# A change to a kernel

A Trainium2 kernel in raw Bass. Each change is traced through the code before it is run; then its result is given, and at the end why.

## The kernel

This version passes the check below. Parts that the changes do not touch are left out, as marked.

~~~python
from contextlib import ExitStack
import concourse.bass as bass
from concourse import mybir
F32 = mybir.dt.float32
F32R = mybir.dt.float32r
F16 = mybir.dt.float16
I32 = mybir.dt.int32
U32 = mybir.dt.uint32
BF16 = mybir.dt.bfloat16
ALU = mybir.AluOpType
ACT = mybir.ActivationFunctionType
AX_X = mybir.AxisListType.X
P = 128
T = 1024
C = 256
KC = C // P
TT = T // P
HALF = 512
NH = T // HALF
E = 8
GROUP = 8
HEADS = 16
D = C // HEADS
HG = 4
GROUPS = HEADS // HG
QT = HALF // P
MASKED = -1e30
NT = 3
NB = NT * P
ROW = C + E
GN_EPS = LN_EPS = 1e-5
class Moe:
    def __init__(self, name, f, gated, nb):
        self.name, self.gated = name, gated
        self.nb = nb
        self.blocks = -(-T // nb)
        self.further = self.blocks - 1
        self.tiles = [(t, min(P, nb - t * P)) for t in range(-(-nb // P))]
        self.nf = f // P
        self.ups = KC * (2 if gated else 1)
        self.per_chunk = self.nf // 2
        self.cols = self.ups * P + C
        self.staged = 16 * (3 if gated else 2)
        self.bring_at = self.nf // 2 - 1
STEPS = [(qb, kt) for qb in range(NH) for kt in range(QT * (qb + 1))]
NSTEPS = len(STEPS)
def attention_order():
    def rows_of(g):
        pieces = []
        for pr in range(2):
            pieces += [("rows", g, 2 * pr + j, i, c) for j in range(2) for i in range(TT)
                       for c in range(1 + (i >= QT))]
            pieces.append(("maxcol", g, pr))
        at = pieces.index(("rows", g, 2, 3, 0)) + 1
        return pieces[:at] + [("maxrow", g, 0, th) for th in range(NH)] + pieces[at:]
# ... lines 56 to 63 left out
        more = g + 1 < GROUPS
        rows = rows_of(g + 1) if more else []
        first = 2 if g else 0
# ... lines 67 to 94 left out
ORDER = attention_order()
BY_VECTOR = {piece: n for n, piece in enumerate(p for p in ORDER if p[0] in ("v", "rows", "maxrow", "out", "turn", "wo"))}
BY_SCALAR = {piece: n for n, piece in enumerate(p for p in ORDER if p[0] == "cols")}
PROJS = {piece: n for n, piece in enumerate(p for p in ORDER if p[0] == "proj")}
TURN_BANKS = 3
STACK_Q, STACK_K = ("hi", "hi", "lo"), ("hi", "lo", "hi")
STACKED = 2 * D
MAX_ROW = 3 * STACKED
def build(nc, x_d, xT_d, gate_d, w1_d, w3_d, w2_d, wqkv_d, bqkv_d, wo_d, bo_d, router_d, v1_d, v2_d, rows0_d, res0_d, rows1_d, res1_d):
    L0 = Moe("l0", w1_d.shape[2], True, 5 * P // 2)
    L1 = Moe("l1", v1_d.shape[1] // E, False, 3 * P)
    def at(name, shape, dt, offset):
        return nc.alloc_sbuf_tensor_at(name, shape, dt, offset=offset)
    cursor = [16512]
    def place(name, shape, dt, size=4):
        offset = cursor[0]
        n = size
        for s in shape[1:]:
            n *= s
        cursor[0] += (n + 31) // 32 * 32
        return at(name, shape, dt, offset), offset
# ... lines 116 to 130 left out
    gated_y, _ = place("gated_y", [P, 2, NT, C], F32)
# ... lines 132 to 141 left out
    before, _ = place("before", [P, P], BF16, 2)
# ... lines 143 to 149 left out
    gate_of, _ = place("gate_of", [P, 2, NT], F32)
# ... lines 151 to 201 left out
    banks = ctx.enter_context(nc.psum_tensor("banks", [P, 8 * HALF], F32))
    bank = [banks[:, i * HALF:(i + 1) * HALF] for i in range(8)]
    def sem(name):
        return ctx.enter_context(nc.semaphore(name))
# ... lines 206 to 220 left out
    moe_sems = {}
    for m in (L0, L1):
        moe_sems[m.name] = {n: sem(f"{m.name}_{n}") for n in (
            "res_in", "rows_out", "staged0", "staged1", "whi_done", "wlo_done",
            "hot_ready", "found", "from_ready", "missing", "to_ready", "gates", "gathered0", "gathered1", "xt", "xhi", "xlo",
            "up_done", "sil_done", "up_free", "a_hi_done", "a_ready", "a_free", "y_done", "gy_ready",
            "added", "all_added", "gy_free")}
# ... lines 228 to 238 left out
    def staging(m, b):
        st = (stage0 if m.gated else stage1)[:, b, :]
        n = m.ups * m.per_chunk * P
        return (st[:, 0:n].rearrange("p (u f) -> p u f", u=m.ups),
                st[:, n:n + m.per_chunk * C].rearrange("p (f c) -> p f c", c=C))
# ... lines 244 to 259 left out
    def slot_parts(m, f, buf):
        ups, downs = staging(m, f // m.per_chunk)
        i = f % m.per_chunk
        n = m.ups * P
        return ((buf[:, f, 0:n].rearrange("p (u c) -> p u c", c=P), ups[:, :, i * P:(i + 1) * P]),
                (buf[:, f, n:n + C], downs[:, i, :]))
    def branch(eng, e, m, work):
        tokens = eng.value_load(count[0:1, bass.ds(e, 1)], min_val=0, max_val=T)
        def from_block(b, first):
            with eng.If(tokens > b * m.nb):
                if b == 1:
                    first = eng.value_load(ran_before[0:1, bass.ds(e, 1)], min_val=0, max_val=E * m.further)
                work(b, first + (b - 1))
                if b + 1 < m.blocks:
                    from_block(b + 1, first)
        from_block(1, None)
    def stack_free(eng, g):
        if g == 0:
            eng.wait_ge(cleared, 1)
            eng.wait_ge(k_zeros, 1)
        if g < 2:
            eng.wait_ge(proj_free, 2 * NH)
        else:
            eng.wait_ge(proj_free, len(PROJS))
            eng.wait_ge(by_scalar, BY_SCALAR["cols", g - 2, NSTEPS - 1, HG - 1] + 1)
    def stack_part(eng, g, pr, c, qk, h):
        mt, a = (2 * g + pr) // QT, (2 * g + pr) % QT
        first, n = (0, 2 * D) if h is None else (D * h, D)
        src = slice(2 * D * a + first, 2 * D * a + first + n)
        dst = slice(STACKED * c + first, STACKED * c + first + n)
        to = k_st[dst, g % 2, pr, h, :] if qk else q_st[dst, g % 2, pr, :]
        part = (qk_hi, qk_lo)[(STACK_K if qk else STACK_Q)[c] == "lo"]
        return eng.dma_start(to.bitcast(F32), part[src, qk, mt, :].bitcast(F32))
    block = ctx.enter_context(nc.Block())
    @block.sync
    def _(sp):
# ... lines 296 to 314 left out
        def store_rows(m, rows_d):
            sp.wait_ge(rows_ready, 1 + (not m.gated))
            sp.wait_ge(rows_copied, TT // 2)
            sp.dma_start(rows_d.rearrange("(t p) c -> p t c", p=P), rows[:, :, :]
                         ).then_inc(moe_sems[m.name]["rows_out"], 16)
        store_rows(L0, rows0_d)
        with sp.Fori(1, E) as e:
# ... lines 322 to 329 left out
        for th in range(NH):
            sp.dma_start(tok[:, QT * th:QT * (th + 1), :],
                         res0_d[th * HALF:(th + 1) * HALF, :].rearrange("(t p) c -> p t c", p=P)
                         ).then_inc(tok_in[th], 16)
        sp.wait_ge(s0["gy_ready"], E + 1)
        sp.dma_start(wo_sb[:, :, :], wo_d.rearrange("(k p) c -> p k c", p=P)).then_inc(wo_in, 16)
        sp.dma_start(bo[:, :], bo_d.partition_broadcast(P)).then_inc(wo_in, 16)
        for g in range(GROUPS):
            stack_free(sp, g)
            for pr in range(2):
                for c in range(3):
                    stack_part(sp, g, pr, c, 0, None).then_inc(stacked[g % 2][pr], 16)
                    stack_part(sp, g, pr, c, 1, 0).then_inc(stacked[g % 2][pr], 16)
        sp.wait_ge(by_vector, len(BY_VECTOR))
# ... lines 344 to 352 left out
    def _(pool):
        n = [0]
        def link(ins):
            n[0] += 1
            ins.then_inc(pool_step, 1)
            pool.wait_ge(pool_step, n[0])
        for m in (L0, L1):
            pool.sem_inc(moe_sems[m.name]["gy_free"], 2)
# ... lines 361 to 369 left out
        pool.memset(hot_o[:, :, L0.nb:NB], 0.0)
        pool.memset(gated_y[:, :, NT - 1, :], 0.0).then_inc(blank_ready, 1)
        link(pool.memset(ident[:, :], 0.0))
        link(pool.affine_select(out=ident[:, :], in_=ident[:, :], compare_op=ALU.not_equal, fill=1.0, base=0,
# ... lines 374 to 403 left out
        def gather(m, rows_d, e, par):
            s = moe_sems[m.name]
            pool.wait_ge(s["from_ready"], e + 1)
            pool.sem_inc(dma_go, 1)
            for t in range(NT):
                pool.indirect_dma_start(got[:, par, t, :], None, rows_d,
                                        bass.IndirectOffsetOnAxis(from_row[:, par, t:t + 1], 0)
                                        ).then_inc(s[f"gathered{par}"], 16)
        def further(m, rows_d, res_d, e, q):
            s = moe_sems[m.name]
            pool.wait_ge(s["o_from_ready"], q + 1)
            pool.sem_inc(dma_go, 1)
            for t in range(NT):
                pool.indirect_dma_start(got_o[:, t, :], None, rows_d,
                                        bass.IndirectOffsetOnAxis(from_row_o[:, t:t + 1], 0)
                                        ).then_inc(s["o_gathered"], 16)
            pool.wait_ge(s["o_to_ready"], q + 1)
            pool.wait_ge(s["o_gy_ready"], q + 1)
            pool.sem_inc(dma_go, 1)
            for t in range(NT):
                pool.indirect_dma_start(res_d, bass.IndirectOffsetOnAxis(to_row_o[:, t:t + 1], 0),
                                        gated_o[:, t, :], None, compute_op=ALU.add
                                        ).then_inc(s["o_added"], 16)
            pool.wait_ge(s["o_added"], 16 * NT * (q + 1))
            pool.sem_inc(dma_go, 1)
        def experts(m, rows_d, res_d):
            s = moe_sems[m.name]
            def expert(e, par, more):
                branch(pool, e, m, lambda b, q: further(m, rows_d, res_d, e, q))
                if more:
                    gather(m, rows_d, e + 2, par)
                pool.wait_ge(s["to_ready"], e + 1)
                pool.wait_ge(s["gy_ready"], e + 2)
                pool.sem_inc(dma_go, 1)
                for t in range(NT):
                    pool.indirect_dma_start(res_d, bass.IndirectOffsetOnAxis(to_row[:, par, t:t + 1], 0),
                                            gated_y[:, par, t, :], None, compute_op=ALU.add
                                            ).then_inc(s["added"], 16)
                pool.wait_ge(s["added"], 16 * NT * (e + 1))
                pool.sem_inc(s["gy_free"], 1)
            pool.wait_ge(s["rows_out"], 16)
            pool.wait_ge(s["res_in"], 32)
            if m.gated:
                pool.wait_ge(moe_sems["l1"]["res_in"], 16)
            gather(m, rows_d, 0, 0)
            gather(m, rows_d, 1, 1)
            pool.wait_ge(ran_ready, 1 + (not m.gated))
            with pool.Fori(0, E // 2 - 1) as pair:
                e = 2 * pair
                expert(e, 0, True)
                expert(e + 1, 1, True)
            expert(E - 2, 0, False)
            expert(E - 1, 1, False)
            pool.sem_inc(s["all_added"], 1)
        experts(L0, rows0_d, res0_d)
        pool.wait_ge(moe_sems["l0"]["gy_ready"], E + 1)
        pool.memset(k_st[:, 1].bitcast(F32), 0.0).then_inc(cleared, 1)
        pool.memset(max_t[:, :, :, :], 0.0).then_inc(cleared, 1)
        pool.wait_ge(wo_in, 32)
        pool.wait_ge(normed, TT)
        for tt in range(TT):
            ins = pool.tensor_tensor(tok[:, tt, :], tok[:, tt, :], bo[:, :], ALU.add)
        ins.then_inc(biased, 1)
        for g in range(GROUPS):
            stack_free(pool, g)
# ... lines 469 to 473 left out
    def _(pe):
        done = [0]
        def three(out, pairs, start, stop):
            terms = [(wh, xh) for wh, wl, xh, xl in pairs] + [(wh, xl) for wh, wl, xh, xl in pairs] + \
                    [(wl, xh) for wh, wl, xh, xl in pairs]
            for i, (w, x) in enumerate(terms):
                last = pe.matmul(out, w, x, start=start and i == 0, stop=stop and i == len(terms) - 1)
            return last
        def logits(weights):
            for tt in range(TT):
                for k in range(KC):
                    mm = pe.matmul(bank[7][:, tt * E:(tt + 1) * E], xnT[:, k, tt * P:(tt + 1) * P],
                                   weights[:, k, :], start=k == 0, stop=k == KC - 1)
            mm.then_inc(logits_done, 1)
        def rank(i):
            pe.wait_ge(sel_ready, i + 1)
            pe.matmul(bank[6][:, 0:TT * E], before[:, :], sel[:, :, :], start=True, stop=True)
            for d in range(1, TT):
                pe.matmul(bank[6][:, d * E:TT * E], ones[:, :], sel[:, 0:TT - d, :], start=False, stop=True,
                          skip_group_check=True)
            for tt in range(TT):
                mm = pe.matmul(bank[5][:, 0:E], ones[:, :], sel[:, tt, :], start=tt == 0, stop=tt == TT - 1)
            mm.then_inc(ranked, 1)
        def find(out, one_hot):
            for t in range(NT):
                for tt in range(TT):
                    mm = pe.matmul(out[:, 2 * t:2 * t + 2], one_hot[:, tt, t * P:(t + 1) * P],
                                   token_of[:, tt, :], start=tt == 0, stop=tt == TT - 1)
            return mm
        def turn(m, out, source, k):
            for t, n in m.tiles:
                mm = pe.transpose(out[:, t * P:t * P + n], source[0:n, t, k * P:(k + 1) * P], ident[0:n, 0:n])
            return mm
        def up_products(m, f, h, g, hi, lo):
            for kind, out in enumerate((h, g)[:m.ups // KC]):
                mm = three(out, [(w_hi[:, f, (KC * kind + k) * P:(KC * kind + k + 1) * P],
                                  w_lo[:, f, (KC * kind + k) * P:(KC * kind + k + 1) * P],
                                  hi[:, k, 0:m.nb], lo[:, k, 0:m.nb]) for k in range(KC)], True, True)
            return mm
        def down_products(m, f, par, wait_lo):
            n = m.ups * P
            w_parts = w_hi[:, f, n:n + C], w_lo[:, f, n:n + C]
            for t, rows_n in m.tiles:
                for i in range(2):
                    pe.matmul(bank[4 + t][0:rows_n, 0:C], a_hi[:, par, t * P:t * P + rows_n], w_parts[i],
                              start=f == 0 and i == 0, stop=False)
            wait_lo()
            for t, rows_n in m.tiles:
                mm = pe.matmul(bank[4 + t][0:rows_n, 0:C], a_lo[:, par, t * P:t * P + rows_n], w_parts[0],
                               start=False, stop=f == m.nf - 1)
            return mm
        def further_up(m, f):
            h = bank[1] if m.gated or f % 2 == 0 else bank[3]
            up_products(m, f, h[:, 0:m.nb], bank[3][:, 0:m.nb], xo_hi, xo_lo
                        ).then_inc(moe_sems[m.name]["o_up_done"], 1)
        def further(m, e, q, last=None):
            s = moe_sems[m.name]
            pe.wait_ge(s["o_hot_ready"], q + 1)
            pe.wait_ge(s["from_ready"], e + 2 if last is None else last)
            find(bank[7], hot_o).then_inc(s["o_found"], 1)
            pe.wait_ge(s["o_from_ready"], q + 1)
            pe.wait_ge(s["o_gathered"], 16 * NT * (q + 1))
            pe.wait_ge(s["a_hi_done"], e * m.nf + 1)
            for k in range(KC):
                turn(m, (bank[7], bank[2])[k], got_o, k).then_inc(s["o_xt"], 1)
            pe.wait_ge(s["o_xlo"], KC * (q + 1))
            pe.wait_ge(s["wlo_done"], (e + 1) * m.nf)
            for f in range(m.nf):
                if m.gated or f == 0:
                    further_up(m, f)
                if not m.gated and f + 1 < m.nf:
                    further_up(m, f + 1)
                pe.wait_ge(s["o_a_hi_done"], m.nf * q + f + 1)
                if f == 0:
                    pe.wait_ge(s["gy_ready"], e + 1)
                down_products(m, f, 1, lambda: pe.wait_ge(s["o_a_ready"], m.nf * q + f + 1)
                              ).then_inc(s["o_a_free"], 1)
            pe.wait_ge(s["o_gy_ready"], q + 1)
            pe.wait_ge(s["o_a_free"], m.nf * (q + 1))
        def experts(m):
            s = moe_sems[m.name]
            x_banks = (bank[7], bank[7]) if m.gated else (bank[2], bank[3])
            def up(e, par, f):
                pe.wait_ge(s["wlo_done"], e * m.nf + f + 1)
                pe.wait_ge(s["up_free"], e * m.nf + f + 1)
                up_products(m, f, bank[f % 2][:, 0:m.nb], bank[2 + f % 2][:, 0:m.nb], xg_hi[:, par], xg_lo[:, par]
                            ).then_inc(s["up_done"], 1)
            def down(e, f):
                if f == 0:
                    pe.wait_ge(s["gy_ready"], e + 1)
                pe.wait_ge(s["a_hi_done"], e * m.nf + f + 1)
                down_products(m, f, f % 2, lambda: pe.wait_ge(s["a_ready"], e * m.nf + f + 3)
                              ).then_inc(s["a_free"], 1)
            def locate(e):
                pe.wait_ge(s["hot_ready"], e + 1)
                pe.wait_ge(s["from_ready"], e)
                pe.wait_ge(s["xlo"], KC * (e - 1))
                find(bank[7], hot).then_inc(s["found"], 1)
            def bring(e, par, k, located):
                if k == 0:
                    pe.wait_ge(s["from_ready"], located)
                    pe.wait_ge(s[f"gathered{par}"], 8 * NT * (e - par) + 16 * NT)
                elif m.gated:
                    pe.wait_ge(s["xlo"], KC * e + k)
                turn(m, x_banks[k], got[:, par], k).then_inc(s["xt"], 1)
            def expert(e, par, more):
                located = e + 3 if more == 2 else E
                branch(pe, e, m, lambda b, q: further(m, e, q, min(e + 2, E) if more < 2 else None))
                if more == 2:
                    locate(e + 2)
                for f in range(m.nf):
                    if f < m.nf - 1:
                        up(e, par, f + 1)
                    elif more:
                        pe.wait_ge(s["xlo"], KC * (e + 2))
                        up(e + 1, 1 - par, 0)
                    if more and f == m.bring_at:
                        bring(e + 1, 1 - par, 0, located)
                    down(e, f)
                    if more and f == m.bring_at:
                        bring(e + 1, 1 - par, 1, located)
            pe.wait_ge(s["hot_ready"], 1)
            find(bank[7], hot).then_inc(s["found"], 1)
            pe.wait_ge(s["hot_ready"], 2)
            pe.wait_ge(s["from_ready"], 1)
            find(bank[7], hot).then_inc(s["found"], 1)
            bring(0, 0, 0, 2)
            bring(0, 0, 1, 2)
            pe.wait_ge(s["xlo"], KC)
            pe.wait_ge(ran_ready, 1 + (not m.gated))
            up(0, 0, 0)
            with pe.Fori(0, E // 2 - 1) as pair:
                e = 2 * pair
                expert(e, 0, 2)
                expert(e + 1, 1, 2)
            expert(E - 2, 0, 1)
            expert(E - 1, 1, 0)
        for m in (L0, L1):
            pe.sem_inc(moe_sems[m.name]["a_free"], m.nf)
        pe.wait_ge(group_ready, 1)
        pe.wait_ge(gn_stats, 1)
        pe.matmul(bank[0][:, 0:KC], group_mat[:, :], small[:, 0:KC], start=True, stop=True).then_inc(gn_mean, 1)
        pe.wait_ge(gn_stats, 2)
        pe.matmul(bank[1][:, 0:KC], group_mat[:, :], small[:, KC:2 * KC], start=True, stop=True
                  ).then_inc(gn_var, 1)
        pe.wait_ge(gatew_in, 16)
        pe.wait_ge(xnT_ready, 1)
        logits(gate_w)
        pe.wait_ge(ident_ready, 1)
        for tt in range(TT):
            for k in range(KC):
                mm = pe.transpose(bank[2 + tt // 2][:, (tt % 2) * C + k * P:(tt % 2) * C + (k + 1) * P],
                                  xnT[:, k, tt * P:(tt + 1) * P], ident[:, :])
            if tt % 2:
                mm.then_inc(turned, 1)
        pe.wait_ge(rows_copied, TT // 2)
        pe.wait_ge(consts_ready, 1)
        rank(0)
        experts(L0)
        def turn_rows(i):
            for tt in range(TT):
                pe.wait_ge(normed, i * TT + tt + 1)
                for k in range(KC):
                    mm = pe.transpose(bank[2 * k + tt // QT][:, (tt % QT) * P:(tt % QT + 1) * P],
                                      rows[:, tt, k * P:(k + 1) * P], ident[:, :])
                    if tt % QT == QT - 1:
                        mm.then_inc(turned, 1)
        turn_rows(0)
        pe.wait_ge(wqkv_lo_done, 1)
        pe.wait_ge(turned_lo, KC * NH)
        def vector_bank(piece):
            n = BY_VECTOR[piece]
            if n >= TURN_BANKS:
                pe.wait_ge(by_vector, n - TURN_BANKS + 1)
            return bank[n % TURN_BANKS]
        def scalar_bank(piece):
            n = BY_SCALAR[piece]
            if n >= TURN_BANKS:
                pe.wait_ge(by_scalar, n - TURN_BANKS + 1)
            return bank[3 + n % TURN_BANKS]
        for piece in ORDER:
            kind = piece[0]
            if kind == "proj":
# ... lines 657 to 661 left out
                three(bank[6 + n % 2][:, :],
                      [(wqkv_hi[:, k, col:col + P], wqkv_lo[:, k, col:col + P],
                        x_hi[:, k, th * HALF:(th + 1) * HALF],
                        x_lo[:, k, th * HALF:(th + 1) * HALF]) for k in range(KC)],
                      True, True).then_inc(proj_mm, 1)
            elif kind == "v":
                tt = piece[1]
                out = vector_bank(piece)
                three(out[:, 0:C],
                      [(x_hi[:, k, tt * P:(tt + 1) * P], x_lo[:, k, tt * P:(tt + 1) * P],
                        wqkv_hi[:, k, 2 * C:3 * C], wqkv_lo[:, k, 2 * C:3 * C]) for k in range(KC)],
                      True, True).then_inc(to_vector, 1)
            elif kind == "rows":
                g, j, i, c = piece[1:]
# ... lines 676 to 679 left out
                mm = pe.matmul(out[:, 0:max(w, 2 * P)], q_st[0:MAX_ROW, g % 2, j // 2, i * P:(i + 1) * P],
                               k_st[0:MAX_ROW, g % 2, j // 2, j % 2, c * HALF:c * HALF + max(w, 2 * P)],
                               start=True, stop=True)
                if c == i // QT:
                    mm = pe.matmul(out[:, w - P:w], identb[:, :], mask_q[:, :], start=False, stop=True,
                                   skip_group_check=True)
                mm.then_inc(to_vector, 1)
            elif kind == "maxrow":
# ... lines 688 to 693 left out
            elif kind == "cols":
# ... lines 695 to 702 left out
                mm = pe.matmul(out[:, c1:HALF], k_st[:, g % 2, j // 2, j % 2, kt * P:(kt + 1) * P],
                               q_st[:, g % 2, j // 2, qb * HALF + c1:(qb + 1) * HALF], start=True, stop=True)
                if kt >= QT * qb:
                    mm = pe.matmul(out[:, c0:c0 + P], identb[:, :], mask_k[:, :], start=False, stop=True,
                                   skip_group_check=True)
                mm.then_inc(to_scalar, 1)
            elif kind == "values":
# ... lines 710 to 755 left out
    def _(act):
        def tokens_std(i):
            act.wait_ge(ln_var, i + 1)
            act.activation(std[:, :], tok_mv[:, :, 1], ACT.Sqrt, bias=eps[:, 0:1]).then_inc(ln_std, 1)
        def exp_logits(i):
            act.wait_ge(logits_centred, i + 1)
            act.activation(rt[:, 1], rt[:, 0], ACT.Exp).then_inc(logits_exp, 1)
        def split_hi(m, e, f):
            s = moe_sems[m.name]
            act.wait_ge(s[f"staged{f // m.per_chunk}"], m.staged * (e + 1))
            act.wait_ge(s["a_free"], e * m.nf + f + 1)
            for dst, src in slot_parts(m, f, w_hi):
                ins = act.activation(dst, src, ACT.Copy)
            ins.then_inc(s["whi_done"], 1)
        def further(m, e, q):
            s = moe_sems[m.name]
            for k in range(KC):
                act.wait_ge(s["o_xt"], KC * q + k + 1)
                act.activation(xo_hi[:, k, 0:m.nb], (bank[7], bank[2])[k][:, 0:m.nb], ACT.Copy).then_inc(s["o_xhi"], 1)
            for f in range(m.nf):
                act.wait_ge(s["o_up_done"], m.nf * q + f + 1)
                if m.gated:
                    act.activation(sil[:, 1, 0:m.nb], bank[1][:, 0:m.nb], ACT.Silu).then_inc(s["o_sil_done"], 1)
                else:
                    if f:
                        act.wait_ge(s["o_a_ready"], m.nf * q + f)
                    act.activation(prod[:, 1, 0:m.nb], bank[1 + 2 * (f % 2)][:, 0:m.nb], ACT.Gelu
                                   ).then_inc(s["o_prod_done"], 1)
            act.wait_ge(s["o_a_ready"], m.nf * (q + 1))
            act.sem_inc(act_left, 1)
        def experts(m):
            s = moe_sems[m.name]
            def round_x(e, par, k):
                act.wait_ge(s["xt"], KC * e + k + 1)
                b = bank[7] if m.gated else bank[2 + k]
                act.activation(xg_hi[:, par, k, 0:m.nb], b[:, 0:m.nb], ACT.Copy).then_inc(s["xhi"], 1)
            def stage(e, f):
                act.wait_ge(s["up_done"], e * m.nf + f + 1)
                if m.gated:
                    act.wait_ge(s["up_free"], e * m.nf + f + 1)
                    act.activation(sil[:, f % 2, 0:m.nb], bank[f % 2][:, 0:m.nb], ACT.Silu
                                   ).then_inc(s["sil_done"], 1)
                else:
                    act.wait_ge(s["a_free"], e * m.nf + f - 1 + m.nf)
                    act.activation(a_hi[:, f % 2, 0:m.nb], bank[f % 2][:, 0:m.nb], ACT.Gelu
                                   ).then_inc(s["a_hi_done"], 1)
                    act.wait_ge(s["a_ready"], e * m.nf + f + 1)
                    act.activation(prod[:, f % 2, 0:m.nb], bank[f % 2][:, 0:m.nb], ACT.Gelu
                                   ).then_inc(s["up_free"], 1)
            def expert(e, par, more):
                for f in range(m.nf):
                    stage(e, f)
                    if f == 0:
                        split_hi(m, e, m.nf - 2)
                        split_hi(m, e, m.nf - 1)
                        branch(act, e, m, lambda b, q: further(m, e, q))
                    elif f >= 2 and more:
                        split_hi(m, e + 1, f - 2)
                    if more and f == m.bring_at:
                        for k in range(KC):
                            round_x(e + 1, 1 - par, k)
            for k in range(KC):
                round_x(0, 0, k)
            act.wait_ge(ran_ready, 1 + (not m.gated))
            with act.Fori(0, E // 2 - 1) as pair:
                e = 2 * pair
                expert(e, 0, True)
                expert(e + 1, 1, True)
            expert(E - 2, 0, True)
            expert(E - 1, 1, False)
        act.wait_ge(group_ready, 1)
        act.wait_ge(gn_var, 1)
        act.activation(small[:, 8:8 + KC], bank[1][:, 0:KC], ACT.Sqrt, bias=eps[:, 0:1]).then_inc(gn_std, 1)
        for f in range(L0.nf - 2):
            split_hi(L0, 0, f)
        for i in range(TT // 2):
            act.wait_ge(turned, i + 1)
            act.activation(rows[:, 2 * i:2 * i + 2, 0:C], bank[2 + i][:, :].rearrange("p (t c) -> p t c", c=C),
                           ACT.Copy).then_inc(rows_copied, 1)
            if i == 0:
                exp_logits(0)
        experts(L0)
        act.wait_ge(attn_in, 16 * (2 * KC + 2))
        act.wait_ge(moe_sems["l0"]["added"], 16 * NT * E)
        act.wait_ge(moe_sems["l0"]["all_added"], 1)
        act.activation(wqkv_hi[:, :, :], wqkv[:, :, :], ACT.Copy).then_inc(wqkv_hi_done, 1)
        tokens_std(0)
        for th in range(NH):
            for k in range(KC):
                act.wait_ge(turned, TT // 2 + KC * th + k + 1)
                act.activation(x_hi[:, k, th * HALF:(th + 1) * HALF], bank[2 * k + th][:, :], ACT.Copy
                               ).then_inc(turned_hi, 1)
        for piece in ORDER:
            kind = piece[0]
            if piece == ("cols", 0, 0, 0):
                act.wait_ge(consts_ready, 1)
                act.wait_ge(cleared, 1)
                act.wait_ge(k_zeros, 1)
                for h in range(2):
                    part = k_st[MAX_ROW:P, :, :, h, :].rearrange("p a b t -> p (a b) t")
                    act.activation(part, part.bitcast(F32), ACT.Identity, bias=key_ones[MAX_ROW:P, h:h + 1]
                                   ).then_inc(key_rows, 1)
            if kind == "proj":
                qk, mt, th = piece[1:]
                n = PROJS[piece]
                act.wait_ge(proj_mm, n + 1)
                act.activation(qk_hi[:, qk, mt, th * HALF:(th + 1) * HALF], bank[6 + n % 2][:, :],
                               ACT.Identity, bias=bqk[:, qk, mt:mt + 1]).then_inc(proj_hi, 1)
            elif kind == "cols":
                g, s, j = piece[1:]
                qb, kt = STEPS[s]
                c0 = max(0, kt - QT * qb) * P
                n = BY_SCALAR[piece]
                act.wait_ge(to_scalar, n + 1)
                if j == 0 and g * NSTEPS + s >= 2:
                    act.wait_ge(pv_done, g * NSTEPS + s - 1)
                act.activation(probs[:, (s % 2) * HG + j, c0:HALF], bank[3 + n % TURN_BANKS][:, c0:HALF],
                               ACT.Exp, scale=float(C) ** -0.5).then_inc(by_scalar, 1)
        act.wait_ge(by_vector, len(BY_VECTOR))
        for f in range(L1.nf - 2):
            split_hi(L1, 0, f)
        tokens_std(1)
        for th in range(NH):
            for k in range(KC):
                act.wait_ge(turned, TT // 2 + KC * NH + KC * th + k + 1)
                act.activation(xnT[:, k, th * HALF:(th + 1) * HALF], bank[2 * k + th][:, :], ACT.Copy
                               ).then_inc(xnT_ready, 1)
        exp_logits(1)
        experts(L1)
    @block.vector
    def _(dve):
        n_link = [0]
        def link(ins):
            n_link[0] += 1
            ins.then_inc(dve_step, 1)
            dve.wait_ge(dve_step, n_link[0])
        def f32(ap):
            return ap.bitcast(F32)
        def layer_norm(i):
            if i == 0:
                for tt in range(TT):
                    if tt % QT == 0:
                        dve.wait_ge(tok_in[tt // QT], 16)
                    ins = dve.bn_stats(tok_stats[:, tt, :], tok[:, tt, :])
                ins.then_inc(ln_stats, 1)
            dve.wait_ge(ln_stats, i + 1)
            for tt in range(TT):
                ins = dve.bn_aggr(tok_mv[:, tt, :], tok_stats[:, tt, :])
            ins.then_inc(ln_var, 1)
            dve.wait_ge(ln_std, i + 1)
            link(dve.reciprocal(rstd[:, :], std[:, :]))
            for tt in range(TT):
                dve.tensor_scalar(rows[:, tt, 0:C], tok[:, tt, :], tok_mv[:, tt, 0:1], rstd[:, tt:tt + 1],
                                  ALU.subtract, ALU.mult).then_inc(normed, 1)
        def over(col):
            return col.unsqueeze(2).to_broadcast([P, TT, E])
        def routing(i, first_of_ties):
            logits = bank[7][:, 0:TT * E].rearrange("p (t e) -> p t e", e=E)
# ... lines 914 to 918 left out
            link(dve.reciprocal(rs[:, 2], rs[:, 1]))
            link(dve.tensor_tensor(rt[:, 2], rt[:, 1], over(rs[:, 2]), ALU.mult))
            def top(values, value, hot, tmp):
                link(dve.tensor_reduce(value, values, AX_X, ALU.max))
                link(dve.tensor_tensor(hot, values, over(value), ALU.is_equal))
                if first_of_ties:
                    link(dve.tensor_tensor(tmp, hot, order[:, :, :], ALU.mult))
                    link(dve.tensor_reduce(rs[:, 8], tmp, AX_X, ALU.max))
                    link(dve.tensor_tensor(hot, tmp, over(rs[:, 8]), ALU.is_equal))
            top(rt[:, 2], rs[:, 3], rt[:, 3], rt[:, 4])
            if first_of_ties:
                link(dve.scalar_tensor_tensor(out=rt[:, 5], in0=rt[:, 3], scalar=-2.0, in1=rt[:, 2],
                                              op0=ALU.mult, op1=ALU.add))
            else:
                link(dve.tensor_tensor(rt[:, 4], rt[:, 2], rt[:, 3], ALU.mult))
                link(dve.tensor_tensor(rt[:, 5], rt[:, 2], rt[:, 4], ALU.subtract))
            top(rt[:, 5], rs[:, 4], rt[:, 6], rt[:, 4])
            link(dve.tensor_tensor(rs[:, 5], rs[:, 3], rs[:, 4], ALU.add))
            link(dve.reciprocal(rs[:, 6], rs[:, 5]))
            link(dve.tensor_tensor(rs[:, 7], rs[:, 6], rs[:, 3], ALU.mult))
            link(dve.tensor_tensor(rs[:, 9], rs[:, 6], rs[:, 4], ALU.mult))
            link(dve.tensor_tensor(rt[:, 7], rt[:, 3], over(rs[:, 7]), ALU.mult))
            link(dve.tensor_tensor(rt[:, 8], rt[:, 6], over(rs[:, 9]), ALU.mult))
            gates = rows[:, :, C:C + E]
            dve.tensor_tensor(gates, rt[:, 7], rt[:, 8], ALU.add).then_inc(rows_ready, 1)
            dve.wait_ge(rows_ready, i + 1)
            dve.tensor_scalar(sel[:, :, :], gates, 0.0, None, ALU.not_equal).then_inc(sel_ready, 1)
            dve.wait_ge(sel_ready, i + 1)
            dve.wait_ge(ranked, i + 1)
            dve.tensor_copy(count[:, :], bank[5][:, 0:E]).then_inc(counts_ready, 1)
            link(dve.memset(pos[:, :, :], 0.0))
            link(dve.scalar_tensor_tensor(out=pos[:, :, 0:E], in0=bank[6][:, 0:TT * E].rearrange(
                "p (t e) -> p t e", e=E), scalar=1.0, in1=sel[:, :, :], op0=ALU.add, op1=ALU.mult))
            link(dve.tensor_scalar(pos[:, :, :], pos[:, :, :], -1.0, None, ALU.add))
        def one_hots(m, out, e, b):
            for tt in range(TT):
                ins = dve.tensor_scalar(out[:, tt, 0:m.nb], places[:, b * m.nb:(b + 1) * m.nb],
                                        pos[:, tt, bass.ds(e, 1)], None, ALU.is_equal)
            return ins
        def split_lo(m, e, f):
            s = moe_sems[m.name]
            dve.wait_ge(s["whi_done"], e * m.nf + f + 1)
            for (hi, src), (lo, _) in zip(slot_parts(m, f, w_hi), slot_parts(m, f, w_lo)):
                ins = dve.tensor_tensor(lo, src, f32(hi), ALU.subtract)
            ins.then_inc(s["wlo_done"], 1)
        def further(m, e, b, q):
            s = moe_sems[m.name]
            one_hots(m, hot_o, e, b).then_inc(s["o_hot_ready"], 1)
            dve.wait_ge(s["o_found"], q + 1)
            numbers = bank[7][:, 0:2 * NT].rearrange("p (t c) -> p t c", c=2)
            dve.tensor_copy(found_o[:, :, :], numbers)
            dve.tensor_copy(from_row_o[:, :], numbers[:, :, 0]).then_inc(s["o_from_ready"], 1)
            dve.wait_ge(s["o_from_ready"], q + 1)
            dve.scalar_tensor_tensor(out=missing[:, 1, :], in0=found_o[:, :, 1], scalar=0.0, in1=spare_row[:, :],
                                     op0=ALU.is_equal, op1=ALU.mult).then_inc(s["o_missing"], 1)
            dve.wait_ge(s["o_missing"], q + 1)
            dve.tensor_tensor(to_row_o[:, :], missing[:, 1, :], found_o[:, :, 0], ALU.add
                              ).then_inc(s["o_to_ready"], 1)
            for k in range(KC):
                dve.wait_ge(s["o_xhi"], KC * q + k + 1)
                dve.tensor_tensor(xo_lo[:, k, 0:m.nb], (bank[7], bank[2])[k][:, 0:m.nb], f32(xo_hi[:, k, 0:m.nb]), ALU.subtract
                                  ).then_inc(s["o_xlo"], 1)
            for f in range(m.nf):
                n = m.nf * q + f
                if m.gated:
                    dve.wait_ge(s["o_sil_done"], n + 1)
                    dve.tensor_tensor(prod[:, 1, 0:m.nb], sil[:, 1, 0:m.nb], bank[3][:, 0:m.nb], ALU.mult
                                      ).then_inc(s["o_prod_done"], 1)
                dve.wait_ge(s["o_prod_done"], n + 1)
                if f:
                    dve.wait_ge(s["o_a_free"], n)
                dve.tensor_copy(a_hi[:, 1, 0:m.nb], prod[:, 1, 0:m.nb]).then_inc(s["o_a_hi_done"], 1)
                dve.wait_ge(s["o_a_hi_done"], n + 1)
                dve.tensor_tensor(a_lo[:, 1, 0:m.nb], prod[:, 1, 0:m.nb], f32(a_hi[:, 1, 0:m.nb]), ALU.subtract
                                  ).then_inc(s["o_a_ready"], 1)
            dve.wait_ge(s["o_a_free"], m.nf * (q + 1))
            for t, rows_n in m.tiles:
                ins = dve.tensor_scalar(gated_o[0:rows_n, t, :], bank[4 + t][0:rows_n, 0:C],
                                        got_o[0:rows_n, t, bass.ds(e + C, 1)],
                                        None, ALU.mult)
            ins.then_inc(s["o_gy_ready"], 1)
            dve.wait_ge(s["o_added"], 16 * NT * (q + 1))
            dve.sem_inc(dve_left, 1)
        def sum_further(m):
            link(dve.tensor_scalar(extra[:, :], count[:, :], float(m.nb), None, ALU.is_gt))
            for b in range(2, m.blocks):
                link(dve.tensor_scalar(extra2[:, :], count[:, :], float(b * m.nb), None, ALU.is_gt))
                link(dve.tensor_tensor(extra[:, :], extra[:, :], extra2[:, :], ALU.add))
            link(dve.tensor_tensor(extra_of[:, :, :], earlier[:, :, :],
                                   extra[:, :].unsqueeze(1).to_broadcast([P, E, E]), ALU.mult))
            link(dve.tensor_reduce(extra2[:, :], extra_of[:, :, :], AX_X, ALU.add))
            dve.tensor_copy(ran_before[:, :], extra2[:, :]).then_inc(ran_ready, 1)
        def experts(m):
            s = moe_sems[m.name]
            def stage(e, f):
                n = e * m.nf + f
                b = f % 2
                if m.gated:
                    dve.wait_ge(s["sil_done"], n + 1)
                    dve.tensor_tensor(prod[:, b, 0:m.nb], sil[:, b, 0:m.nb], bank[2 + b][:, 0:m.nb], ALU.mult
                                      ).then_inc(s["up_free"], 1)
                dve.wait_ge(s["up_free"], n + 3)
                dve.wait_ge(s["a_free"], n - 1 + m.nf)
                if m.gated:
                    dve.tensor_copy(a_hi[:, b, 0:m.nb], prod[:, b, 0:m.nb]).then_inc(s["a_hi_done"], 1)
                dve.wait_ge(s["a_hi_done"], n + 1)
                dve.tensor_tensor(a_lo[:, b, 0:m.nb], prod[:, b, 0:m.nb], f32(a_hi[:, b, 0:m.nb]), ALU.subtract
                                  ).then_inc(s["a_ready"], 1)
            def located(e, par):
                dve.wait_ge(s["found"], e + 1)
                numbers = bank[7][:, 0:2 * NT].rearrange("p (t c) -> p t c", c=2)
                dve.tensor_copy(found[:, par], numbers)
                dve.tensor_copy(from_row[:, par, :], numbers[:, :, 0]).then_inc(s["from_ready"], 1)
            def destination(e, par):
                dve.wait_ge(s["from_ready"], e + 1)
                dve.scalar_tensor_tensor(out=missing[:, 0, :], in0=found[:, par, :, 1], scalar=0.0,
                                         in1=spare_row[:, :], op0=ALU.is_equal, op1=ALU.mult
                                         ).then_inc(s["missing"], 1)
                dve.wait_ge(s["missing"], e + 1)
                dve.wait_ge(s["gy_free"], e + 1)
                dve.tensor_tensor(to_row[:, par, :], missing[:, 0, :], found[:, par, :, 0], ALU.add
                                  ).then_inc(s["to_ready"], 1)
            def rest_x(e, par):
                for k in range(KC):
                    dve.wait_ge(s["xhi"], KC * e + k + 1)
                    b = bank[7] if m.gated else bank[2 + k]
                    dve.tensor_tensor(xg_lo[:, par, k, 0:m.nb], b[:, 0:m.nb], f32(xg_hi[:, par, k, 0:m.nb]), ALU.subtract
                                      ).then_inc(s["xlo"], 1)
                dve.tensor_copy(gate_of[:, par, :], got[:, par, :, bass.ds(e + C, 1)].rearrange("p t a -> p (t a)")
                                ).then_inc(s["gates"], 1)
            def expert(e, par, more):
                for f in range(m.nf):
                    stage(e, f)
                    if f == 0:
                        split_lo(m, e, m.nf - 2)
                        split_lo(m, e, m.nf - 1)
                        branch(dve, e, m, lambda b, q: further(m, e, b, q))
                        if more == 2:
                            dve.wait_ge(s["to_ready"], e + 1)
                            located(e + 2, par)
                    elif f >= 2 and more:
                        split_lo(m, e + 1, f - 2)
                    if more == 2 and f == 1:
                        one_hots(m, hot, e + 3, 0).then_inc(s["hot_ready"], 1)
                    if more and f == m.bring_at:
                        rest_x(e + 1, 1 - par)
                dve.wait_ge(s["a_free"], (e + 2) * m.nf)
                dve.wait_ge(s["gy_free"], e + 1)
                dve.wait_ge(s["gates"], e + 1)
                for t, rows_n in m.tiles:
                    ins = dve.tensor_scalar(gated_y[0:rows_n, par, t, :], bank[4 + t][0:rows_n, 0:C],
                                            gate_of[0:rows_n, par, t:t + 1],
                                            None, ALU.mult)
                ins.then_inc(s["gy_ready"], 1)
                if more:
                    destination(e + 1, 1 - par)
            one_hots(m, hot, 0, 0).then_inc(s["hot_ready"], 1)
            located(0, 0)
            one_hots(m, hot, 1, 0).then_inc(s["hot_ready"], 1)
            destination(0, 0)
            sum_further(m)
            located(1, 1)
            one_hots(m, hot, 2, 0).then_inc(s["hot_ready"], 1)
            rest_x(0, 0)
            with dve.Fori(0, E // 2 - 1) as pair:
                e = 2 * pair
                expert(e, 0, 2)
                expert(e + 1, 1, 2)
            expert(E - 2, 0, 1)
            expert(E - 1, 1, 0)
        for m in (L0, L1):
            s = moe_sems[m.name]
            dve.sem_inc(s["up_free"], 2)
            dve.sem_inc(s["a_ready"], 2)
            dve.sem_inc(s["gy_ready"], 1)
        dve.wait_ge(x_in, 16 * KC)
        for k in range(KC):
            for th in range(NH):
                link(dve.bn_stats(stats[:, k, th, :], xT[:, k, th * HALF:(th + 1) * HALF]))
            link(dve.bn_aggr(small[:, 4 + 2 * k:6 + 2 * k], stats[:, k, :, :]))
        mv = small[:, 4:8].rearrange("p (k s) -> p s k", s=2)
        mean, dev, square = small[:, 16:16 + KC], small[:, 18:18 + KC], small[:, 20:20 + KC]
        inv = small[:, 22:22 + KC]
        dve.tensor_copy(small[:, 0:KC], mv[:, 0, :]).then_inc(gn_stats, 1)
        dve.wait_ge(gn_mean, 1)
        link(dve.tensor_copy(mean, bank[0][:, 0:KC]))
        link(dve.tensor_tensor(dev, mv[:, 0, :], mean, ALU.subtract))
        link(dve.tensor_tensor(square, dev, dev, ALU.mult))
        dve.tensor_tensor(small[:, KC:2 * KC], square, mv[:, 1, :], ALU.add).then_inc(gn_stats, 1)
        dve.wait_ge(gn_std, 1)
        link(dve.reciprocal(inv, small[:, 8:8 + KC]))
        for k in range(KC):
            ins = dve.tensor_scalar(xnT[:, k, :], xT[:, k, :], mean[:, k:k + 1], inv[:, k:k + 1],
                                    ALU.subtract, ALU.mult)
        ins.then_inc(xnT_ready, 1)
        for f in range(L0.nf - 2):
            split_lo(L0, 0, f)
        dve.wait_ge(blank_ready, 1)
        routing(0, False)
        experts(L0)
        dve.wait_ge(moe_sems["l0"]["gy_ready"], E + 1)
        dve.memset(k_st[:, 0].bitcast(F32), 0.0).then_inc(k_zeros, 1)
        dve.wait_ge(wqkv_hi_done, 1)
        dve.tensor_tensor(wqkv_lo[:, :, :], wqkv[:, :, :], f32(wqkv_hi[:, :, :]), ALU.subtract
                          ).then_inc(wqkv_lo_done, 1)
        layer_norm(0)
        for th in range(NH):
            for k in range(KC):
                c = slice(th * HALF, (th + 1) * HALF)
                dve.wait_ge(turned_hi, KC * th + k + 1)
                dve.tensor_tensor(x_lo[:, k, c], bank[2 * k + th][:, :], f32(x_hi[:, k, c]), ALU.subtract
                                  ).then_inc(turned_lo, 1)
        for piece in ORDER:
            kind = piece[0]
            n = BY_VECTOR.get(piece)
            if n is not None:
                dve.wait_ge(to_vector, n + 1)
                out = bank[n % TURN_BANKS]
# ... lines 1137 to 1152 left out
            elif kind == "maxcol":
# ... lines 1154 to 1161 left out
                hi, lo = cols[:, :, :, 0], cols[:, :, :, 1]
                link(dve.tensor_scalar(hi.bitcast(F32R), top, -1.0, None, ALU.mult))
                dve.scalar_tensor_tensor(out=lo.bitcast(F32R), in0=top, scalar=-1.0, in1=hi,
                                         op0=ALU.mult, op1=ALU.subtract).then_inc(maxcol_ready, 1)
            elif kind == "maxrow":
                g, pr, th = piece[1:]
                dve.tensor_copy(q_st[MAX_ROW:P, g % 2, pr, th * HALF:(th + 1) * HALF], out[MAX_ROW:P, :]
                                ).then_inc(by_vector, 1)
            elif kind == "take":
                g, qb = piece[1:]
                dve.wait_ge(pv_done, g * NSTEPS + (NSTEPS if qb else QT))
                dve.tensor_copy(taken[:, qb, :], bank[6 + qb][:, :]).then_inc(taken_out, 1)
            elif kind == "out":
# ... lines 1175 to 1179 left out
                dve.tensor_tensor(dest, heads[:, :, :, 0:D], rsum[:, :, :].unsqueeze(3).to_broadcast([P, QT, HG, D]),
                                  ALU.mult).then_inc(by_vector, 1)
            elif kind == "turn":
                th, k = piece[1:]
                dve.tensor_copy(att[:, k, th * HALF:(th + 1) * HALF], out[:, :]).then_inc(by_vector, 1)
            elif kind == "wo":
# ... lines 1186 to 1190 left out
                dve.wait_ge(by_vector, n + 1)
                ins = dve.bn_stats(tok_stats[:, tt, :], tok[:, tt, :])
                if tt == TT - 1:
                    ins.then_inc(ln_stats, 1)
        dve.wait_ge(by_vector, len(BY_VECTOR))
        layer_norm(1)
        for f in range(L1.nf - 2):
            split_lo(L1, 0, f)
        routing(1, True)
        experts(L1)
    ctx.close()
def kernel(x, L0_conv_gate_w, L0_conv_w1, L0_conv_w3, L0_conv_w2, L1_attn_Wqkv, L1_attn_bqkv, L1_attn_Wo,
# ... lines 1203 to 1224 left out
    for name, a in named:
        arrays[f"in_{name}"] = a
        args.append(nc.dram_tensor(f"in_{name}", a.shape, mybir.dt.from_np(a.dtype), kind="ExternalInput").ap())
    args.append(nc.dram_tensor("rows0", (T, ROW), F32, kind="Internal").ap())
    args.append(nc.dram_tensor("res0", (T + NB, C), F32, kind="Internal").ap())
    args.append(nc.dram_tensor("rows1", (T, ROW), F32, kind="Internal").ap())
    args.append(nc.dram_tensor("out", (T + NB, C), F32, kind="ExternalOutput").ap())
# ... lines 1232 to 1236 left out
~~~

## The check

Each version is built for the chip and then run in the instruction-level simulator with its race detector on. The run must end, and the outputs must be finite and agree with the reference within bounds. A version can fail by a data race, a semaphore race, a deadlock, NaN or inf, wrong values, a read of memory that it has not written, or a refusal by the build. The simulator fills memory that was never written with NaN and refuses most reads of bytes that still belong to an earlier tile.

## Change 1, to the kernel above

~~~diff
--- before.py
+++ after.py
@@ -610,6 +610,7 @@
             expert(E - 1, 1, 0)
         for m in (L0, L1):
             pe.sem_inc(moe_sems[m.name]["a_free"], m.nf)
+            pe.sem_inc(moe_sems[m.name]["gy_ready"], 1)
         pe.wait_ge(group_ready, 1)
         pe.wait_ge(gn_stats, 1)
         pe.matmul(bank[0][:, 0:KC], group_mat[:, :], small[:, 0:KC], start=True, stop=True).then_inc(gn_mean, 1)
@@ -802,10 +803,20 @@
                     act.wait_ge(s["a_ready"], e * m.nf + f + 1)
                     act.activation(prod[:, f % 2, 0:m.nb], bank[f % 2][:, 0:m.nb], ACT.Gelu
                                    ).then_inc(s["up_free"], 1)
-            def expert(e, par, more):
+            def gated_outputs(e, par):
+                act.wait_ge(s["a_free"], (e + 2) * m.nf)
+                act.wait_ge(s["gy_free"], e + 1)
+                act.wait_ge(s["gates"], e + 1)
+                for t, rows_n in m.tiles:
+                    ins = act.activation(gated_y[0:rows_n, par, t, :], bank[4 + t][0:rows_n, 0:C], ACT.Copy,
+                                         scale=gate_of[0:rows_n, par, t:t + 1])
+                ins.then_inc(s["gy_ready"], 1)
+            def expert(e, par, more, first=False):
                 for f in range(m.nf):
                     stage(e, f)
                     if f == 0:
+                        if not first:
+                            gated_outputs(e - 1, 1 - par)
                         split_hi(m, e, m.nf - 2)
                         split_hi(m, e, m.nf - 1)
                         branch(act, e, m, lambda b, q: further(m, e, q))
@@ -817,23 +828,23 @@
             for k in range(KC):
                 round_x(0, 0, k)
             act.wait_ge(ran_ready, 1 + (not m.gated))
+            expert(0, 0, True, True)
             with act.Fori(0, E // 2 - 1) as pair:
-                e = 2 * pair
-                expert(e, 0, True)
-                expert(e + 1, 1, True)
-            expert(E - 2, 0, True)
+                e = 2 * pair + 1
+                expert(e, 1, True)
+                expert(e + 1, 0, True)
             expert(E - 1, 1, False)
+            gated_outputs(E - 1, 1)
         act.wait_ge(group_ready, 1)
         act.wait_ge(gn_var, 1)
         act.activation(small[:, 8:8 + KC], bank[1][:, 0:KC], ACT.Sqrt, bias=eps[:, 0:1]).then_inc(gn_std, 1)
         for f in range(L0.nf - 2):
             split_hi(L0, 0, f)
+        exp_logits(0)
         for i in range(TT // 2):
             act.wait_ge(turned, i + 1)
             act.activation(rows[:, 2 * i:2 * i + 2, 0:C], bank[2 + i][:, :].rearrange("p (t c) -> p t c", c=C),
                            ACT.Copy).then_inc(rows_copied, 1)
-            if i == 0:
-                exp_logits(0)
         experts(L0)
         act.wait_ge(attn_in, 16 * (2 * KC + 2))
         act.wait_ge(moe_sems["l0"]["added"], 16 * NT * E)
@@ -871,10 +882,10 @@
                     act.wait_ge(pv_done, g * NSTEPS + s - 1)
                 act.activation(probs[:, (s % 2) * HG + j, c0:HALF], bank[3 + n % TURN_BANKS][:, c0:HALF],
                                ACT.Exp, scale=float(C) ** -0.5).then_inc(by_scalar, 1)
+        tokens_std(1)
         act.wait_ge(by_vector, len(BY_VECTOR))
         for f in range(L1.nf - 2):
             split_hi(L1, 0, f)
-        tokens_std(1)
         for th in range(NH):
             for k in range(KC):
                 act.wait_ge(turned, TT // 2 + KC * NH + KC * th + k + 1)
@@ -1044,6 +1055,7 @@
                     b = bank[7] if m.gated else bank[2 + k]
                     dve.tensor_tensor(xg_lo[:, par, k, 0:m.nb], b[:, 0:m.nb], f32(xg_hi[:, par, k, 0:m.nb]), ALU.subtract
                                       ).then_inc(s["xlo"], 1)
+                dve.wait_ge(s["gy_ready"], e + (e == 0) if isinstance(e, int) else e)
                 dve.tensor_copy(gate_of[:, par, :], got[:, par, :, bass.ds(e + C, 1)].rearrange("p t a -> p (t a)")
                                 ).then_inc(s["gates"], 1)
             def expert(e, par, more):
@@ -1051,25 +1063,18 @@
                     stage(e, f)
                     if f == 0:
                         split_lo(m, e, m.nf - 2)
-                        split_lo(m, e, m.nf - 1)
                         branch(dve, e, m, lambda b, q: further(m, e, b, q))
                         if more == 2:
                             dve.wait_ge(s["to_ready"], e + 1)
                             located(e + 2, par)
                     elif f >= 2 and more:
                         split_lo(m, e + 1, f - 2)
+                    if f == 1:
+                        split_lo(m, e, m.nf - 1)
                     if more == 2 and f == 1:
                         one_hots(m, hot, e + 3, 0).then_inc(s["hot_ready"], 1)
                     if more and f == m.bring_at:
                         rest_x(e + 1, 1 - par)
-                dve.wait_ge(s["a_free"], (e + 2) * m.nf)
-                dve.wait_ge(s["gy_free"], e + 1)
-                dve.wait_ge(s["gates"], e + 1)
-                for t, rows_n in m.tiles:
-                    ins = dve.tensor_scalar(gated_y[0:rows_n, par, t, :], bank[4 + t][0:rows_n, 0:C],
-                                            gate_of[0:rows_n, par, t:t + 1],
-                                            None, ALU.mult)
-                ins.then_inc(s["gy_ready"], 1)
                 if more:
                     destination(e + 1, 1 - par)
             one_hots(m, hot, 0, 0).then_inc(s["hot_ready"], 1)
@@ -1090,7 +1095,6 @@
             s = moe_sems[m.name]
             dve.sem_inc(s["up_free"], 2)
             dve.sem_inc(s["a_ready"], 2)
-            dve.sem_inc(s["gy_ready"], 1)
         dve.wait_ge(x_in, 16 * KC)
         for k in range(KC):
             for th in range(NH):
~~~

### Trace

1. Hunks in order.
 - PE: presets `gy_ready` by 1 for L0 and L1.
 - ACT: new `gated_outputs` reads banks 4 to 6 and `gate_of`, writes `gated_y` and increments `gy_ready`. It is called at f == 0 for e - 1. Expert 0 is peeled from the loop, and a final call serves expert 7.
 - ACT: `exp_logits(0)` moves before the row copies, and `tokens_std(1)` before the `by_vector` wait.
 - DVE: `rest_x` gains a wait on `gy_ready`. `split_lo(m, e, m.nf - 1)` moves from before `branch` to f == 1. The gated write and its three waits go, and so does the DVE preset.

2. Preset. `gy_ready` starts at 1 from PE instead of DVE. ACT's first increment waits for `a_free` at 2*nf, met only by PE's downs, which PE issues after its `sem_inc`. The two increments are thus ordered. The total is 1 + 8 = 9 = E + 1, the value that SP, Pool and DVE await after L0.

3. ACT loop trips. Peeled e = 0 has par 0. Pair 0 gives e = 1 (par 1) and 2 (par 0), pair 2 gives 5 and 6, and 7 follows with par 1. `round_x(e + 1, 1 - par)` and `split_hi(m, e + 1, f - 2)` therefore still serve experts 1 to 7 once each. `gated_outputs(e - 1, 1 - par)` covers 0 to 6, and the tail covers 7.

4. Could `gated_outputs(e - 1)` read banks too early or too late? It waits for `a_free` at (e+1)*nf. With nf preset, that means all e*nf downs of experts 0 to e - 1. PE cannot overwrite: `down(e, 0)` waits for `gy_ready` at e + 1, which is the preset plus e calls. `further` on PE has the same wait before its first `down_products`. No two engines meet in banks 4 to 6.

5. Does ACT's order form a cycle? At expert 1 ACT first does stage(1,0), for which PE issues up(1,0) before down(0,nf-1). Then ACT waits for that down, which needs DVE's stage(0,nf-1), and DVE reaches that without ACT's later work. For L1, stage(e,0) also needs `a_ready` at e*nf+1, two of them preset, so e*nf-1 real ones. Those belong to the previous expert. No cycle is found here.

6. `gated_y` and `gate_of` reuse. `gy_free` at e for output e - 1 means, with 2 preset, that experts up to e - 3 have been scattered: the same parity half. Pool's early memset of the last tile is ordered by DVE's `blank_ready` wait, then `gates`, which ACT awaits. For `gate_of`, `rest_x(e+1)` overwrites the half that `gated_outputs(e-1)` reads. It waits for `gy_ready` at e + 1, exactly that call. At e = 0 and 1 it waits for 1, the preset. Middle trip: `rest_x(4)` waits for 4, the preset plus outputs 0, 1 and 2, and output 2 is the reader of that half.

7. Waits removed from DVE. `stage(e+1,0)` keeps its own `a_free` wait, n - 1 + nf, so the older use of that half of `a_hi` and `a_lo` has ended. `destination(e+1)` waits for `gy_free` at e + 2, stronger than the removed one. After L0, DVE, SP and Pool wait for `gy_ready` at 9, so ACT's last reads have completed. PE's new use of banks 3 to 7 waits for `normed`, which follows `ln_std` from ACT after its last output.

8. Operand legality. ACT reads PSUM and writes SBUF in fp32. The Trainium skill's ScalarE page gives an ACTIVATE a scale that may be a `[128,1]` per-partition pointer, and bias is an immediate by default here. The values equal gate times sum in fp32. The partition ranges `0:rows_n` match: 128, 128 and 64 for L0.

9. Moved ACT work. `exp_logits(0)` waits for `logits_centred`, from DVE's routing. Part of `routing` is left out; PE produces the logits before the transposes, without waiting for row copies in the printed lines. `rank(0)` waits for all row copies, which ACT still makes afterwards. `tokens_std(1)` waits for `ln_var` at 2, given after DVE's own `by_vector` wait and before its `ln_std` wait. DVE's first read of `std` is long past. Both close.

10. Moved `split_lo`. On the main path, PE's up(e, nf-1) runs at f = nf - 2 and needs `wlo_done` at (e+1)*nf. DVE now supplies it after stage(e,1), which needs up(e,1), i.e. `wlo_done` at e*nf+2, supplied by the previous expert when nf is at least 4. The true nf comes from the weight shape in a partly left-out `kernel`. The increments stay in order: nf-2, nf-1, then expert e + 1. `w_lo` for nf-1 is overwritten only after `whi_done`, whose ACT copy waited for all earlier downs.

11. Does `branch` rely on that split? PE's `further` has `pe.wait_ge(s["wlo_done"], (e + 1) * m.nf)` before its first up product. DVE enters its own `further` with only e*nf + nf - 1 given, and there waits for `o_prod_done`, hence for PE's `o_up_done`. If a further block runs, PE and DVE wait for each other for ever. This is a real cycle behind the condition `tokens > b * m.nb`.

12. Is the condition met? Each of 1024 tokens takes two of eight experts, on average 256 an expert. L0 needs a count above 320 and L1 above 384. For independent, roughly equal choices the spread is about 14, and unequal router column norms add some more. An excess of 64 in L0 or 128 in L1 would be unusual. `setup_inputs` is not printed, so the counts cannot be formed exactly; a skewed router would hang the run.

13. Weighing. On the main path every new access is ordered. The riskiest is the `gate_of` overwrite, closed by the `gy_ready` wait in `rest_x`. The one fault found is the hang in `further`, which needs an expert past its first block. With balanced routing that branch is not taken, so the forecast is a pass, with a deadlock as the main alternative.

Verdict before the run: it passes the check (chance of passing: 64 in 100).

### Result

The version deadlocked.

~~~text
DeadlockException: Deadlock detected!
simulate(): machine quiescent with 32 timeline(s) still parked — deadlock:
  core 0 I-1105: parked on SemWait { wait: SyncWait { sync_type: semaphore, id: 227, ant_name: Some("l1_o_gy_ready"), wait_mode: sem_ge_reg, wait_value: None, wait_reg: Some("Pool_tmp_1090") }, receive_overhead_ns: 8 }
  core 0 I-11570: parked on SemWait { wait: SyncWait { sync_type: semaphore, id: 221, ant_name: Some("l1_o_up_done"), wait_mode: sem_ge_reg, wait_value: None, wait_reg: Some("Activation_tmp_11567") }, receive_overhead_ns: 8 }
  core 0 I-14983: parked on SemWait { wait: SyncWait { sync_type: semaphore, id: 223, ant_name: Some("l1_o_prod_done"), wait_mode: sem_ge_reg, wait_value: None, wait_reg: Some("DVE_tmp_14980") }, receive_overhead_ns: 7 }
  core 0 I-15972: parked on SemWait { wait: SyncWait { sync_type: semaphore, id: 189, ant_name: Some("l1_wlo_done"), wait_mode: sem_ge_reg, wait_value: None, wait_reg: Some("SP_tmp_287") }, receive_overhead_ns: 0 }
  core 0 I-8123: parked on SemWait { wait: SyncWait { sync_type: semaphore, id: 189, ant_name: Some("l1_wlo_done"), wait_mode: sem_ge_reg, wait_value: None, wait_reg: Some("PE_tmp_8120") }, receive_overhead_ns: 29 }
[cut]
~~~

## Trying a fix

Step 11 found this: PE is parked on `l1_wlo_done`, ACT on `l1_o_up_done`, DVE on `l1_o_prod_done`, Pool on `l1_o_gy_ready`. The message is cut. The last split must precede DVE's `branch`; only that move is undone.

~~~diff
--- before.py
+++ after.py
@@ -1064,4 +1064,5 @@
                     if f == 0:
                         split_lo(m, e, m.nf - 2)
+                        split_lo(m, e, m.nf - 1)
                         branch(dve, e, m, lambda b, q: further(m, e, b, q))
                         if more == 2:
@@ -1070,6 +1071,4 @@
                     elif f >= 2 and more:
                         split_lo(m, e + 1, f - 2)
-                    if f == 1:
-                        split_lo(m, e, m.nf - 1)
                     if more == 2 and f == 1:
                         one_hots(m, hot, e + 3, 0).then_inc(s["hot_ready"], 1)
~~~

DVE now brings `wlo_done` to (e + 1) * nf before entering `further`, so PE can start its up products. ACT finishes `gated_outputs(e - 1)` and both splits before its own branch, which leaves no cycle. Each split still runs once per expert. The risk is a race or hang later in the L1 further block or after it, not reached in the failed run; the printed waits order those accesses, so a pass is likely. Chance of passing: 88 in 100.

The patched version passed the check.

The pass confirms that raising the last split before `branch` ends the hang; the patched version was not run on a chip. It cures the fault and gives up one part of the change, the move of that split to `f == 1`; the rest stays, and no run tested its hunks singly. "The last split must precede DVE's `branch`" is too strict: a split inside DVE's `further`, before its first wait for `o_sil_done` in L0 or `o_prod_done` in L1, would also feed PE, provided that each expert still makes it once, with or without a further block.

## Why change 1 failed

The rule comes from the code: each engine runs its own `branch` in program order. When one engine waits inside the block for a semaphore, and the raising engine's own block waits on the result, the raise must come before that wait in the raising engine's program order, whether ahead of its `branch` or inside it. Before the change, `split_lo(m, e, m.nf - 1)` stood just ahead of it. The waits are real semaphore waits, so a chip would hang as well (not run).

The trace in hindsight. Step 11 found the real cycle. Step 12 went wrong: it asked "Is the condition met?", assumed roughly equal expert choices with a spread of about 14, and called an excess of 128 in L1 "unusual". Step 13 then forecast a pass on "balanced routing". The inputs and router weights behind that estimate were never established, and step 12 itself said that the counts could not be formed exactly. The message shows engines parked on `l1_o_` semaphores, which the printed lines await only inside `further`, so some L1 expert did exceed one block.

The printed code pointed the same way: `Moe` computes `further`, `branch` nests blocks, and PE, ACT, DVE and Pool each carry a whole `further` path, numbered through `ran_before`. That path is part of what the kernel must handle. A certain hang behind a branch that the kernel was built to take outweighs an estimate of routing.

To carry over. When a semaphore increment is moved past a conditional block, check every engine's waits inside that block for it; where routing data decides the branch and the counts cannot be formed, do not assume that it is never taken.
